# A change to a kernel

A Trainium2 kernel in raw Bass. Each change is traced through the code before it is run; then its result is given, and at the end why.

## The inputs

The reference program's inputs, by name, type and shape:

~~~text
L0_attn_u: float32 [4, 1024, 256]
L0_attn_Wq: float32 [256, 256]
L0_attn_bq: float32 [256]
L0_attn_Wk: float32 [256, 256]
L0_attn_bk: float32 [256]
L0_attn_Wv: float32 [256, 256]
L0_attn_bv: float32 [256]
L0_attn_ssm_k_kernel: float32 [256, 512]
L0_attn_ssm_k_D: float32 [256]
L0_attn_ssm_kernel: float32 [32, 512]
L0_attn_D: float32 [32]
L0_attn_Wo: float32 [256, 256]
L0_attn_bo: float32 [256]
L0_ffn_Wr: float32 [256, 8]
L0_ffn_W1: float32 [8, 256, 1024]
L0_ffn_W2: float32 [8, 1024, 256]
L0_c: float32 [4, 256]
L0_wmod: float32 [256, 1536]
~~~

## The kernel

This version passes the check below. Parts that the changes do not touch are left out, as marked.

~~~python
from contextlib import ExitStack, contextmanager
import numpy as np
import concourse.bass as bass
from concourse import mybir
ALU = mybir.AluOpType
ACT = mybir.ActivationFunctionType
AX = mybir.AxisListType
F32 = mybir.dt.float32
I32 = mybir.dt.int32
U32 = mybir.dt.uint32
F32R = mybir.dt.float32r
P = 128
B, L, D = 4, 1024, 256
TB = L // P
TILES = B * TB
DC = D // P
NJ = 8
HEADS = D // NJ
TAPS = 512
HALF = TAPS
FREQS = 2 * HALF
JT = FREQS // P
JR = JT // 2
JP = JT // 2
UNITS = 2 * B
COLS = D // 2
CT = HALF // P
BY_PARITY = (*range(0, CT, 2), *range(1, CT, 2))
OFFS = TAPS // P + 1
TOEP = OFFS * P
PAD = P + TAPS + P
# ... lines 32 to 34 left out
SLOTS = E * CAP
FC = F // P
BLOCKS = CAP // P
NB = (4, 3, 3)
# ... lines 39 to 44 stand in the diff
OUT_ROWS = TOKENS + CAP
LISTS = E * BLOCKS
REST = LISTS - BLOCKS
HALF_ROWS = TOKENS // 2
# ... lines 49 to 64 left out
def constants():
    block, parity, sample = np.meshgrid(np.arange(CT // 2), np.arange(2), np.arange(P), indexing="ij")
    t = (block * 2 * P + sample * 2 + parity).reshape(HALF, 1)
    m = np.arange(HALF // 2)[None, :]
    angle = 2 * np.pi * ((2 * m + 1) * t % (4 * HALF)) / (4 * HALF)
    forward = np.concatenate([np.cos(angle), -np.sin(angle)], axis=1).astype(np.float32)
# ... lines 71 to 89 left out
class Chain:
    def __init__(self, eng, sem):
        self.eng, self.sem, self.base, self.n = eng, sem, 0, 0
    def link(self, instruction):
        self.n += 1
        instruction.then_inc(self.sem, 1)
        self.eng.wait_ge(self.sem, self.base + self.n)
# ... lines 97 to 104 left out
def adaln_block(nc, u, w_qkv, b_all, k_taps, kD, ssm, sD, w_out, Wr, W1, W2, cT, wmod, K, out):
    with ExitStack() as ctx:
        def sb(name, shape, dt=F32):
            return ctx.enter_context(nc.sbuf_tensor(name, shape, dt))
        def sem(name):
            return ctx.enter_context(nc.semaphore(name))
        qkv = sb("qkv", [P, TILES, WIDE])
        qkv_at = nc.sbuf_base - 4 * TILES * WIDE
        arena = sb("arena", [P, ARENA])
# ... lines 114 to 116 left out
        ps = ctx.enter_context(nc.psum_tensor("ps", [P, 8, BANK], F32))
# ... lines 118 to 120 left out
        def parts_at(name, starts, shape):
            return [nc.alloc_sbuf_tensor_at(f"{name}_{part}", shape, F32R, offset=arena_at + 4 * start)
                    for start, part in zip(starts, ("high", "low"))]
        def region(start, size):
            return arena[:, start:start + size]
        R1, R2, FT, IT, KK0, WO0, WQ0, MA0, BI0, T0 = (
            0, 4096, 8192, 12288, 16384, 18432, 18944, 20480, 22528, 23552)
        idle = region(R2 + 2048, 512)
        kkT = region(MA0 + PAD, 1024).rearrange("p (c e) -> p c e", c=CT)
        kk_parity = region(T0 + 1024, 2048)
        wmod_a = region(T0 + 1024, DC * 2 * D).rearrange("p (c n) -> p c n", c=DC)
        wmod_b = region(IT, DC * 4 * D).rearrange("p (c n) -> p c n", c=DC)
        ssm_pad = region(T0 + 3072, PAD)
        mod_row = region(MA0 + PAD, 4 * D)
        kD_row = region(MA0 + PAD + 4 * D, D)
        clamp_a, clamp_b = (region(KK0 + 3328 + D * i, D) for i in range(2))
        x_buf = [region(R1 + 2048 * i, 2048).rearrange("p (t d) -> p t d", t=TB) for i in range(2)]
        h_full = [region(T0 + BANK * i, BANK) for i in range(2)]
        hT_parts = [parts_at(f"hT{i}", (R2 + 2048 * i, (FT, IT)[i] + 2048), [P, DC, L]) for i in range(2)]
        wqkv_parts = [parts_at("wqkv0", (KK0, KK0 + 1536), [P, 3 * D]),
                      parts_at("wqkv1", (KK0 + 768, MA0), [P, 3 * D])]
        wqkvT = region(WQ0, 1536).rearrange("p (c n) -> p c n", c=DC)
        woT = region(WO0, 512).rearrange("p (c n) -> p c n", c=DC)
        bias = region(BI0, 1024)
# ... lines 145 to 159 stand in the diff
        x_again = [region(FT + 2048 * i, 2048).rearrange("p (t d) -> p t d", t=TB) for i in range(2)]
        yT = region(IT, 2048).rearrange("p (c t) -> p c t", c=DC)
        h2T = [region(start, 2048).rearrange("p (c t) -> p c t", c=DC) for start in (R1, R1 + 2048, IT + 2048, IT)]
        wo_gated = region(KK0, 4 * DC * D).rearrange("p (b c n) -> p b c n", b=B, c=DC)
        bo_gated = region(T0 + 3072, B * D).rearrange("p (b n) -> p b n", b=B)
        routing = region(MA0, 2048).rearrange("p (a t e) -> p a t e", a=8, t=TILES)
        logits, _, top_v, top_f, first, second, routed, slot_t = (routing[:, a] for a in range(8))
        both = routing[:, 4:6]
        probs = qkv[:, :, 3 * D:WIDE]
        gate_l = region(T0, 256)
        is_gt = region(T0 + 256, 256)
        is_eq = region(T0 + 512, 256)
        scan = region(T0 + 768, 256)
        rank = region(T0 + 1024, 256)
        keep = region(T0 + 1280, 256)
        ones_l = region(T0 + 1536, 256)
        junk = [region(T0 + start, 256) for start in (1792, 3072, 3328)]
        picked = region(T0 + 2048, 256).rearrange("p (t e) -> p t e", t=TILES)
        top_i = region(T0 + 2304, 256).bitcast(U32).rearrange("p (t e) -> p t e", t=TILES)
        gate_cols = region(T0 + 2816, 256).rearrange("p (r e b q) -> p r e b q", r=2, e=E, b=B)
        row_max, row_sum = (region(T0 + 2560 + TILES * i, TILES) for i in range(2))
        chosen = region(T0 + 2048, 512).rearrange("p (r t e) -> p r t e", r=2, t=TILES)
        slot = region(T0 + 2656, 64).rearrange("p (r t) -> p r t", r=2)
        slot_hi, slot_lo = (region(T0 + 1280 + 64 * i, 64).rearrange("p (r t) -> p r t", r=2) for i in range(2))
        code_rest, after_half, unused = (region(T0 + start, LISTS) for start in (1408, 1536, 1616))
        table = region(T0 + 3584, P + 2 * LISTS + TILES)
        lane, block_id, code, trash = (table[:, lo:hi] for lo, hi in (
            (0, P), (P, P + LISTS), (P + LISTS, P + LISTS + TILES), (P + LISTS + TILES, P + 2 * LISTS + TILES)))
        from_row, to_row = (region(T0 + 3904 + LISTS * i, LISTS).bitcast(U32) for i in range(2))
# ... lines 189 to 202 left out
        ident = sb("ident_sb", [P, P])
        group_ones = sb("group_ones_sb", [P, P])
# ... lines 205 to 228 left out
        count = sb("count", [P, 3])
        need = sb("need", [P, 1])
        row_total = sb("row_total", [P, 1])
        before = sb("before", [P, 1])
# ... lines 233 to 239 stand in the diff
        consts_in, c_in, w_qkv_in, kk_in, kD_in, ssm_in, wmod_in, bias_in, dft_in, idft_in = (
            sem(n) for n in ("consts_in", "c_in", "w_qkv_in", "kk_in", "kD_in", "ssm_in", "wmod_in",
                             "bias_in", "dft_in", "idft_in"))
        eps_set, exp_c, siluT_ready, modT_psum, modT_ready, mod_psum, mod_read, mod_ready, mod_out = (
            sem(n) for n in ("eps_set", "exp_c", "siluT_ready", "modT_psum", "modT_ready", "mod_psum", "mod_read",
                             "mod_ready", "mod_out"))
        ident_in, wo_in = sem("ident_in"), sem("wo_in")
        kkT_ready, kk_spec_psum, ssm_ready, ssm_out = (
            sem(n) for n in ("kkT_ready",
                             "kk_spec_psum", "ssm_ready", "ssm_out"))
        kk_copied = sem("kk_copied")
        x_in = [sem(f"x_in{i}") for i in range(2)]
        w_qkv_high, w_qkv_low, h_full_ready, hT_low = (
            sem(n) for n in ("w_qkv_high", "w_qkv_low", "h_full_ready", "hT_low"))
# ... lines 254 to 261 stand in the diff
            sem(n) for n in ("toep_high", "toep_low", "kv_ready", "kv_high", "kv_low", "mix_psum", "mix_read", "mod_d_in"))
        x_again_in = [sem(f"x_again_in{i}") for i in range(2)]
        wo_ready, head_summed, yT_psum, yT_ready, attn_psum, x2_ready, var2_ready, std2_ready = (
            sem(n) for n in ("wo_ready", "head_summed", "yT_psum", "yT_ready", "attn_psum", "x2_ready",
                             "var2_ready", "std2_ready"))
        bo_ready, x_ready = sem("bo_ready"), sem("x_ready")
        shift_ready, norm2_ready, h2_psum, h2_ready, h2T_psum, h2T_ready, logit_psum, logit_ready = (
            sem(n) for n in ("shift_ready", "norm2_ready", "h2_psum", "h2_ready", "h2T_psum", "h2T_ready",
                             "logit_psum", "logit_ready"))
        centred, exp_done, gate_ready, gateT_psum, count_ready, count_psum, slots_ready, slotT_psum = (
            sem(n) for n in ("centred", "exp_done", "gate_ready", "gateT_psum", "count_ready",
                             "count_psum", "slots_ready", "slotT_psum"))
        w_high, w_low, xeT_high, xeT_low, hid_high, hid_low = (
            sem(n) for n in ("w_high", "w_low", "xeT_high", "xeT_low", "hid_high", "hid_low"))
        waited, table_in, gates_out, rows_out, x2_out = (
            sem(n) for n in ("waited", "table_in", "gates_out", "rows_out", "x2_out"))
        lanes_ready, codes_ready, code_psum, rest_copied, from_ready, to_ready = (
            sem(n) for n in ("lanes_ready", "codes_ready", "code_psum", "rest_copied", "from_ready", "to_ready"))
        w_in = [sem(f"w_in{i}") for i in range(2)]
        xe_in = [sem(f"xe_in{g}") for g in range(GROUPS)]
        xeT_psum, hid_psum, ye_psum, ye_part, ye_sum, ye_ready = (
            sem(n) for n in ("xeT_psum", "hid_psum", "ye_psum", "ye_part", "ye_sum", "ye_ready"))
        added = [sem(f"added{i}") for i in range(RING)]
        modT_ps = ps[:, 0, 0:4 * DC * B].rearrange("p (m c b) -> p m c b", m=4, c=DC)
        tile_view = qkv[:, :, :].rearrange("p (t b) n -> p t b n", b=B)
        def rows_of(b, lo, hi):
            return tile_view[:, :, bass.ds(b, 1), lo:hi].rearrange("p t o n -> p t (o n)")
        def mod_of(table, b, m, shape):
            return table[:, bass.ds(b, 1), m, :].to_broadcast(shape)
        ALL = [P, TB, D]
# ... lines 292 to 300 stand in the diff
        kv_flat = [region(R1 + 2048 * i, 2048) for i in range(2)]
        def parity_tiles(v, parity):
# ... lines 303 to 308 stand in the diff
            even, odd = (parity_tiles(src, o) for o in range(2))
            nc.vector.tensor_tensor(dst[:, 0:JR // 2], even, odd, ALU.add)
            return nc.vector.tensor_tensor(dst[:, JR // 2:JR], even, odd, ALU.subtract)
# ... lines 312 to 319 stand in the diff
            link(nc.vector.scalar_tensor_tensor(s_im[:, :, 1], s_re[:, :, 0], sign[:, 0:1], s_im[:, :, 1], ALU.mult, ALU.add))
        def taps_of(unit):
            return (part[:, :, columns(unit)].unsqueeze(2).to_broadcast([P, JR, 2, COLS]) for part in (kk_real, kk_imag))
        def real_products(link, unit):
            k_re, k_im = taps_of(unit)
            nc.vector.tensor_tensor(t0, k_re, s_re, ALU.mult)
            link(nc.vector.tensor_tensor(t1, k_im, s_im, ALU.mult))
        def real_difference(link):
            link(nc.vector.tensor_tensor(t0, t0, t1, ALU.subtract))
        def imaginary_products(link, unit):
            k_re, k_im = taps_of(unit)
            nc.vector.tensor_tensor(t1, k_re, s_im, ALU.mult)
            link(nc.vector.tensor_tensor(s_re, k_im, s_re, ALU.mult))
# ... lines 333 to 344 stand in the diff
            if piece >= PIECES // 2:
                f = 2 * (piece - PIECES // 2)
                return w2_parts[q][:, part, f:f + 2]
# ... lines 348 to 355 left out
        def _(sp):
# ... lines 357 to 361 left out
            sp.dma_start(ident[:], K["ident"]).then_inc(ident_in, 16)
            sp.dma_start(wqkvT, w_qkv.rearrange("(c p) n -> p c n", p=P)).then_inc(w_qkv_in, 16)
            sp.dma_start(x_buf[1], u_tiles[1]).then_inc(x_in[1], 16)
            sp.dma_start(bias, b_all.to_broadcast([P, 4 * D])).then_inc(bias_in, 16)
# ... lines 366 to 371 left out
            for dst, name in ((sign, "sign"), (group_ones, "group_ones"),
# ... lines 373 to 375 left out
                sp.dma_start(dst[:], K[name]).then_inc(consts_in, 16)
            sp.dma_start(wr_sb[:], Wr.rearrange("(c p) e -> p c e", p=P)).then_inc(consts_in, 16)
# ... lines 378 to 381 left out
            sp.dma_start(idft, K["idft"].rearrange("(j p) t -> p j t", p=P)).then_inc(idft_in, 16)
            sp.wait_ge(mod_ready, 1)
            sp.dma_start(mod_dram[:, :], mod_row[0:B, :]).then_inc(mod_out, 16)
# ... lines 385 to 404 stand in the diff
                    load_toeplitz(h)
                if h == 1:
                    sp.dma_start(woT, w_out.rearrange("(c p) n -> p c n", p=P)).then_inc(wo_in, 16)
                    for b in range(B):
                        sp.dma_start(mod_d[:, b].rearrange("p m d -> p (m d)"),
                                     mod_dram[b:b + 1, :].to_broadcast([P, 4 * D])).then_inc(mod_d_in, 16)
                if h == 3:
                    sp.wait_ge(mod_d_in, 16 * B)
                if 4 <= h < 4 + B:
                    sp.dma_start(row_tiles[h - 4, :, :, 0:D],
                                 mod_d[:, h - 4, 3:4, :].to_broadcast(ALL)).then_inc(gates_out, 16)
# ... lines 416 to 424 left out
            for b in range(B):
# ... lines 426 to 431 left out
                sp.dma_start(out_tiles[b], tile_view[:, :, b, D:2 * D]).then_inc(x2_out, 16)
            for b in range(B):
# ... lines 434 to 438 left out
                sp.dma_start(row_tiles[b, :, :, D:ROW], tile_view[:, :, b, 2 * D:WIDE]).then_inc(rows_out, 16)
# ... lines 440 to 445 left out
        def _(pool):
# ... lines 447 to 452 left out
            nc.gpsimd.tensor_tensor(ssm_pad[0:HEADS, TOEP - 1:TOEP], ssm_pad[0:HEADS, TOEP - 1:TOEP], sD_sb[:],
# ... lines 454 to 457 left out
            for b in range(B):
                for g in range(4):
                    high, low = (hT_parts[b % 2][a][:, g % 2, g // 2 * BANK:(g // 2 + 1) * BANK] for a in range(2))
                    pool.wait_ge(hT_high, 4 * b + g + 1)
                    nc.gpsimd.tensor_tensor(low, h_full[g % 2], high.bitcast(F32), ALU.subtract).then_inc(hT_low, 1)
                    if b == 0 and g == 1:
# ... lines 464 to 470 stand in the diff
                    pool.wait_ge(toep_high, h + 1)
                    nc.gpsimd.tensor_tensor(toep_parts[s][1][:], backwards(toep_raw[s]), toep_parts[s][0][:].bitcast(F32),
                                            ALU.subtract).then_inc(toep_low, 1)
                    for g in range(4):
                        pool.wait_ge(kv_high, 4 * h + g + 1)
                        quarter = slice(512 * g, 512 * g + 512)
# ... lines 477 to 484 left out
            def gather(e, g):
                for j in range(FIRST_BLOCK[g], FIRST_BLOCK[g] + NB[g]):
                    column = e * BLOCKS + j
                    nc.gpsimd.indirect_dma_start(
                        qkv[:, 16 + j, D:WIDE], None, row_dram[:, :],
                        bass.IndirectOffsetOnAxis(ap=from_row[:, column:column + 1], axis=0)).then_inc(xe_in[g], 16)
            def add_rows(e, g):
                for j in range(FIRST_BLOCK[g], FIRST_BLOCK[g] + NB[g]):
# ... lines 493 to 497 left out
                    nc.gpsimd.indirect_dma_start(
                        out[:, :], bass.IndirectOffsetOnAxis(ap=to_row[:, column:column + 1], axis=0),
# ... lines 500 to 520 left out
        def _(act):
            def copy(dst, src):
                return nc.scalar.activation(dst, src, ACT.Copy)
# ... lines 524 to 539 left out
            def h_high(b, pieces=range(4)):
                for g in pieces:
                    half, dc = g // 2, g % 2
                    act.wait_ge(h_full_ready, 4 * b + g + 1)
                    copy(hT_parts[b % 2][0][:, dc, half * BANK:(half + 1) * BANK], h_full[g % 2]).then_inc(hT_high, 1)
# ... lines 545 to 549 left out
            for dc in range(DC):
                copy(wqkv_parts[dc][0][:], wqkvT[:, dc]).then_inc(w_qkv_high, 1)
# ... lines 552 to 557 left out
            for half in range(2):
                act.wait_ge(kk_spec_psum, half + 1)
                nc.scalar.activation(kk_parity[:, 1024 * half:1024 * half + 1024],
                                     ps[:, 2 * half:2 * half + 2].rearrange("p a n -> p (a n)"),
                                     ACT.Copy, scale=1.0 / HALF).then_inc(kk_copied, 1)
            h_high(2)
            normalize_x(3)
            h_high(3)
            def spec_out(unit):
                if unit >= 2:
# ... lines 568 to 589 stand in the diff
                    act.wait_ge(toep_in[s], 16 * hh + 16)
                    act.wait_ge(mix_psum, 4 * h + 1)
                    copy(toep_parts[s][0][:], backwards(toep_raw[s])).then_inc(toep_high, 1)
                    for g in range(4):
                        act.wait_ge(kv_ready, 4 * h + g + 1)
                        quarter = slice(512 * g, 512 * g + 512)
                        copy(kv_parts[s][0][:, quarter], kv_flat[s][:, quarter]).then_inc(kv_high, 1)
            def y_turned(b):
                for g in range(4):
                    act.wait_ge(yT_psum, 4 * b + g + 1)
                    copy(yT[:, g // 2, (g % 2) * BANK:(g % 2 + 1) * BANK], ps[:, g % 2]).then_inc(yT_ready, 1)
            def normalize(b):
# ... lines 602 to 604 left out
                for half in range(2):
                    for t in range(half * TB // 2, (half + 1) * TB // 2):
                        last = nc.scalar.activation(tile_view[:, t, b, 2 * D:3 * D], tile_view[:, t, b, D:2 * D], ACT.Identity,
                                                    scale=std[:, t:t + 1], bias=shift[:, t:t + 1])
                    last.then_inc(norm2_ready, 1)
            def h2_turned(b):
                for g in range(4):
                    half, dc = g // 2, g % 2
                    act.wait_ge(h2T_psum, 4 * b + g + 1)
                    nc.scalar.activation(h2T[b][:, dc, half * BANK:(half + 1) * BANK], ps[:, 2 + g % 2], ACT.Identity,
# ... lines 615 to 635 left out
            def weights_high(e, q, pieces):
                for piece in pieces:
                    copy(w_piece(q, 0, piece), raw_piece(q, piece)).then_inc(w_high, 1)
# ... lines 639 to 645 left out
            def turned(n):
                for dc in range(DC):
                    act.wait_ge(xeT_psum, n + 1)
                    copy(xeT_parts[0][dc], ps[:, 6 + dc]).then_inc(xeT_high, 1)
            def groups(pair, ks):
                for k in ks:
# ... lines 652 to 665 left out
                    for t in range(NB[g]):
# ... lines 667 to 670 left out
                        nc.scalar.activation(y_sb[i], ps[:, 4 + (local + t) % 2, D:2 * D], ACT.Copy,
                                             scale=prob_rows[:, FIRST_BLOCK[g] + t, bass.ds(e, 1)]).then_inc(ye_part, 1)
# ... lines 673 to 678 left out
        def _(dve):
            chain = Chain(dve, chain_v)
            link = chain.link
            def tt(o, a, b_, op):
                return nc.vector.tensor_tensor(o, a, b_, op)
# ... lines 684 to 690 left out
            def finish_stats(b):
# ... lines 692 to 700 left out
                nc.vector.scalar_tensor_tensor(shift[:, first:TB], mean_var[:, first:TB, 0], -1.0, std[:, first:TB],
                                               ALU.mult, ALU.mult).then_inc(x_shift_ready, 1)
                dve.wait_ge(x_shift_ready, b + 1)
            def first_half_stats():
# ... lines 705 to 714 left out
                nc.vector.scalar_tensor_tensor(shift[:, 0:TB // 2], mean_var[:, 0:TB // 2, 0], -1.0, std[:, 0:TB // 2],
                                               ALU.mult, ALU.mult).then_inc(shift_half, 1)
                dve.wait_ge(shift_half, 1)
            def h_rows(b, pieces=range(4)):
                for g in pieces:
                    dc = g % 2
                    dve.wait_ge(hT_psum, 4 * b + g + 1)
                    if 4 * b + g >= 2:
                        dve.wait_ge(hT_low, 4 * b + g - 1)
                    nc.vector.tensor_scalar(h_full[g % 2], ps[:, g], modT[:, 2, dc, b:b + 1], modT[:, 0, dc, b:b + 1],
                                            ALU.mult, ALU.add).then_inc(h_full_ready, 1)
            def clamp(m):
                v = mod_row[0:B, m * D:(m + 1) * D]
                link(nc.vector.tensor_scalar(clamp_b[0:B, :], v, -1.0, None, ALU.mult))
                nc.vector.tensor_scalar(clamp_a[0:B, :], v, 0.0, 2.0, ALU.is_ge, ALU.mult)
                link(tt(clamp_b[0:B, :], clamp_b[0:B, :], v, ALU.max))
                nc.vector.tensor_scalar_max(clamp_b[0:B, :], clamp_b[0:B, :], 0.25)
                link(nc.vector.tensor_scalar_add(clamp_a[0:B, :], clamp_a[0:B, :], -1.0))
                link(tt(v, clamp_a[0:B, :], clamp_b[0:B, :], ALU.mult))
# ... lines 734 to 742 left out
            def taps_joined():
# ... lines 744 to 746 left out
                for dst, part in ((kk_real, real), (kk_imag, imag)):
                    last = join_parities(dst.unsqueeze(2), kk_parity_view[:, part])
                link(last)
            def qkv_rows(b, t):
                dve.wait_ge(qkv_psum, TB * b + t + 1)
                bank = 4 + 2 * (t % 2)
                tt(qkv[:, t * B + b, 0:3 * D], ps[:, bank:bank + 2].rearrange("p a n -> p (a n)")[:, 0:3 * D], bias[:, 0:3 * D],
                   ALU.add).then_inc(qkv_ready, 1)
            def qkv_out(b):
# ... lines 756 to 763 stand in the diff
                        h_rows(0, (2, 3))
                    if b == 0 and t == 2:
                        finish_stats(1)
                    if b == 2 and t == 1:
                        late_modulation()
                    qkv_rows(b, t)
# ... lines 770 to 772 left out
                        for i in range(2):
                            last = tile_stats(b + 2, 2 * (t - TB // 2) + i)
                if b + 2 < B:
# ... lines 776 to 782 stand in the diff
            nc.vector.memset(eps[:], EPS).then_inc(eps_set, 1)
            dve.wait_ge(exp_c, 1)
            link(nc.vector.tensor_scalar_add(c_exp[:], c_exp[:], 1.0))
            link(nc.vector.reciprocal(c_exp[:], c_exp[:]))
            tt(siluT[:], c_sb[:], c_exp[:], ALU.mult).then_inc(siluT_ready, 1)
# ... lines 788 to 798 left out
            tt(wqkv_parts[1][1][:], wqkvT[:, 1], wqkv_parts[1][0][:].bitcast(F32), ALU.subtract).then_inc(w_qkv_low, 1)
# ... lines 800 to 802 left out
            for b in range(B - 1):
                qkv_out(b)
                if b + 2 < B:
                    finish_stats(b + 2)
# ... lines 807 to 836 stand in the diff
                real_difference(link)
# ... lines 838 to 844 stand in the diff
                    k_i = qkv[:, tiles, bass.ds(h * NJ + 2 * D, NJ)].unsqueeze(2).to_broadcast([P, 8, NJ, NJ])
                    v_j = qkv[:, tiles, bass.ds(h * NJ + D, NJ)].unsqueeze(3).to_broadcast([P, 8, NJ, NJ])
                    tt(kv_buf[s][:, tiles], k_i, v_j, ALU.mult).then_inc(kv_ready, 1)
            def gate_and_sum(h, s):
                for g in range(4):
                    tiles = slice(8 * g, 8 * g + 8)
                    q_i = qkv[:, tiles, bass.ds(h * NJ, NJ)].unsqueeze(2).to_broadcast([P, 8, NJ, NJ])
                    dve.wait_ge(mix_psum, 4 * h + g + 6)
                    tt(qy[g], ps[:, 4 * s + g].rearrange("p (t j i) -> p t j i", t=8, i=NJ), q_i,
                       ALU.mult).then_inc(mix_read, 1)
                    dve.wait_ge(mix_read, 4 * h + g + 1 + 8)
# ... lines 856 to 863 stand in the diff
                    products(hh * 2 + s + 2, s)
            dve.wait_ge(mod_d_in, 16 * B)
            dve.wait_ge(wo_in, 16)
            tt(bo_gated, bias[:, 3 * D:4 * D].unsqueeze(1).to_broadcast([P, B, D]), mod_d[:, :, 0, :], ALU.mult).then_inc(bo_ready, 1)
            gate_and_sum(HEADS - 2, 0)
            for b in range(B):
                tt(wo_gated[:, b], woT, mod_d[:, b, 0:1, :].to_broadcast([P, DC, D]), ALU.mult).then_inc(wo_ready, 1)
            gate_and_sum(HEADS - 1, 1)
            def add_bias(b):
                dve.wait_ge(bo_ready, 1)
                dve.wait_ge(x_again_in[b % 2], 16 * (b // 2 + 1))
                tt(x_again[b % 2], x_again[b % 2], bo_gated[:, b:b + 1, :].to_broadcast(ALL), ALU.add).then_inc(x_ready, 1)
            def residual(b):
# ... lines 877 to 879 left out
                tt(rows_of(b, D, 2 * D), att, x_again[b % 2], ALU.add).then_inc(x2_ready, 1)
# ... lines 881 to 883 left out
                for t in range(TB):
                    last = nc.vector.bn_stats(stats[:, t, :], tile_view[:, t, b, D:2 * D])
# ... lines 886 to 892 left out
                nc.vector.scalar_tensor_tensor(shift[:], mean_var[:, :, 0], -1.0, std[:], ALU.mult, ALU.mult).then_inc(shift_ready, 1)
# ... lines 894 to 897 left out
            def centre_logits(b):
# ... lines 899 to 903 left out
                tt(row, row, greatest.unsqueeze(2).to_broadcast(ROUTES), ALU.subtract).then_inc(centred, 1)
# ... lines 905 to 972 left out
            nc.vector.tensor_tensor_scan(scan, ones_l, is_eq, 0.0, ALU.mult, ALU.add).then_inc(count_ready, 1)
# ... lines 974 to 983 left out
            nc.vector.scalar_tensor_tensor(rank, scan, before[:], keep, ALU.add, ALU.mult).then_inc(slots_ready, 1)
            dve.wait_ge(slotT_psum, 1)
            for par in range(2):
                dst = slot_t.rearrange("p (q r b) e -> p q r b e", r=2, b=B)[:, :, par]
# ... lines 988 to 997 left out
            def mark_codes(dst, r, lo, hi):
# ... lines 999 to 1001 left out
                tt(dst, dst.bitcast(F32), code.unsqueeze(2).to_broadcast(shape), ALU.mult).then_inc(codes_ready, 1)
            def mark_lanes(r, c):
                if r:
                    dst, shape = lane_second[:, 4 * c:4 * c + 4], [P, 4, 2, P]
                    lanes = lane.unsqueeze(1).unsqueeze(1).to_broadcast(shape)
                    slots = slot_lo[:, 1, 8 * c:8 * c + 8].rearrange("p (t o) -> p t o", o=2).unsqueeze(3).to_broadcast(shape)
                else:
                    dst, shape = lane_first[:, 8 * c:8 * c + 8], [P, 8, P]
                    lanes = lane.unsqueeze(1).to_broadcast(shape)
                    slots = slot_lo[:, 0, 8 * c:8 * c + 8].unsqueeze(2).to_broadcast(shape)
                tt(dst, lanes, slots, ALU.is_equal).then_inc(lanes_ready, 1)
# ... lines 1013 to 1019 left out
            def weights_low(pieces):
                for piece in pieces:
                    dve.wait_ge(w_high, piece + 1)
                    tt(w_piece(0, 1, piece), raw_piece(0, piece), w_piece(0, 0, piece).bitcast(F32), ALU.subtract).then_inc(w_low, 1)
# ... lines 1024 to 1035 left out
            def turned(n):
                for dc in range(DC):
                    dve.wait_ge(xeT_high, DC * n + dc + 1)
                    tt(xeT_parts[1][dc], ps[:, 6 + dc], xeT_parts[0][dc].bitcast(F32), ALU.subtract).then_inc(xeT_low, 1)
# ... lines 1040 to 1046 left out
            def groups(pair, ks):
                for k in ks:
# ... lines 1049 to 1059 left out
                    for t in range(NB[g]):
                        i, block = (local + t) % RING, FIRST_BLOCK[g] + t
                        dve.wait_ge(ye_part, kb + t + 1)
                        nc.vector.scalar_tensor_tensor(y_sb[i], ps[:, 4 + (local + t) % 2, 0:D], prob_rows[:, block, bass.ds(e, 1)],
                                                       y_sb[i], ALU.mult, ALU.add).then_inc(ye_sum, 1)
                        dve.wait_ge(ye_sum, kb + t + 1)
                        tt(y_sb[i], y_sb[i], gate_rows[:, block], ALU.mult).then_inc(ye_ready, 1)
# ... lines 1067 to 1074 left out
        def _(pe):
            mm, transpose = nc.tensor.matmul, nc.tensor.transpose
# ... lines 1077 to 1110 left out
            def h_transposes(b, pieces=range(4)):
# ... lines 1112 to 1120 left out
                for g in pieces:
                    half, dc = g // 2, g % 2
                    if b >= 1:
                        pe.wait_ge(h_full_ready, 4 * (b - 1) + g + 1)
                    for t in range(4):
                        last = transpose(ps[:, g, t * P:(t + 1) * P],
                                         x_buf[b % 2][:, half * 4 + t, dc * P:(dc + 1) * P], ident[:])
                    last.then_inc(hT_psum, 1)
            def qkv_products(b, tiles):
                pe.wait_ge(hT_low, 4 * b + 2 * (tiles[0] // (TB // 2)) + 2)
                for tb in tiles:
                    bank = 4 + 2 * (tb % 2)
                    if b >= 1 or tb >= 2:
                        pe.wait_ge(qkv_ready, TB * b + tb - 1)
                    in_order = slice(tb * P, (tb + 1) * P)
                    every_other = slice(tb // 2 * 2 * P + tb % 2, tb // 2 * 2 * P + 2 * P, 2)
                    for lo, hi, times in ((0, 512, in_order), (512, 768, every_other)):
                        for dc in range(DC):
                            for i, (a, x) in enumerate(PASSES):
                                last = mm(ps[:, bank + lo // BANK, 0:hi - lo], hT_parts[b % 2][a][:, dc, times],
                                          wqkv_parts[dc][x][:, lo:hi], start=dc == 0 and i == 0, stop=dc == DC - 1 and i == 2)
                    last.then_inc(qkv_psum, 1)
# ... lines 1143 to 1148 stand in the diff
                pe.wait_ge(qkv_ready, TB * (b + 1))
                pe.wait_ge(h_full_ready, 4 * B)
                for j in range(JP):
                    pe.wait_ge(spec_ready, JP * unit + j + 1)
                    for parity in range(2):
                        for c in range(parity, CT, 2):
                            e = slice(2 * D + columns(unit).start, 2 * D + columns(unit).stop)
                            halves = tile_view[:, c::CT, b, e]
                            last = mm(ps[:, j, parity * D:(parity + 1) * D].rearrange("p (h e) -> p h e", h=2),
                                      dft[:, c, j * P:(j + 1) * P], halves, start=c == parity, stop=c == CT - 2 + parity)
                    last.then_inc(spec_psum, 1)
            def inverse(unit):
                pe.wait_ge(qkv_ready, TB * B)
                for i, c in enumerate(BY_PARITY):
                    if i % 2 == 0:
                        pe.wait_ge(fold_ready[i // 2], unit + 1)
# ... lines 1165 to 1171 stand in the diff
                    qkv_products(0, range(1))
                    h_transposes(0, (2, 3))
                    qkv_products(0, range(1, TB // 2))
                else:
# ... lines 1176 to 1197 stand in the diff
                    pe.wait_ge(toep_low, h + 1)
                    for g in range(4):
                        pe.wait_ge(kv_low, 4 * h + g + 1)
                        pe.wait_ge(mix_read, 4 * h + g + 1)
# ... lines 1202 to 1206 left out
                        for n, (o, lo) in enumerate(steps):
                            cnt = (2 * g + 2 - lo) * B
                            src = slice((lo - o) * B * 64, (lo - o) * B * 64 + cnt * 64)
                            for i, (a, x) in enumerate(PASSES):
                                last = mm(ps[:, 4 * s + g, (lo - 2 * g) * B * 64:BANK],
# ... lines 1212 to 1214 left out
            def y_transposes(b):
                for g in range(4):
# ... lines 1217 to 1221 left out
                    for t in range(4):
                        tb = (g % 2) * 4 + t
                        last = transpose(ps[:, g % 2, t * P:(t + 1) * P],
                                         tile_view[:, tb, b, (g // 2) * P:(g // 2 + 1) * P], ident[:])
# ... lines 1226 to 1238 left out
            def h2_transposes(b):
                if 1 <= b < B - 1:
                    pe.wait_ge(logit_ready, b)
                for g in range(4):
                    half, dc = g // 2, g % 2
                    if dc == 0:
                        pe.wait_ge(norm2_ready, 2 * b + half + 1)
# ... lines 1246 to 1284 left out
            for i in range(BITS // 2):
                pe.wait_ge(count_ready, i + 1)
                mm(ps[:, 1, 0:3], group_ones[:], count[:], start=True, stop=True).then_inc(count_psum, 1)
                rows_back(i + 1)
            pe.wait_ge(count_ready, BITS // 2 + 1)
            mm(ps[:, 1, 0:1], group_ones[:], count[:, 0:1], start=True, stop=True).then_inc(count_psum, 1)
            for n in (2, 3):
                pe.wait_ge(count_ready, BITS // 2 + n)
                mm(ps[:, 1, 0:1], group_before[:], row_total[:], start=True, stop=True).then_inc(count_psum, 1)
# ... lines 1294 to 1394 left out
~~~

## The check

Each version is built for the chip and then run in the instruction-level simulator with its race detector on. The run must end, and the outputs must be finite and agree with the reference within bounds. A version can fail by a data race, a semaphore race, a deadlock, NaN or inf, wrong values, a read of memory that it has not written, or a refusal by the build. The simulator fills memory that was never written with NaN and refuses most reads of bytes that still belong to an earlier tile.

## Change 1, to the kernel above

~~~diff
--- before.py
+++ after.py
@@ -39,6 +39,7 @@
 GROUPS = len(NB)
 FIRST_BLOCK = tuple(sum(NB[:g]) for g in range(GROUPS))
 RING = 4
+FILL_FIRST, FILL_HEADS = 4, 24
 PAIRS = (E - 2) // 2
 WIDE = 3 * D + E
 ROW = 2 * D + E
@@ -145,15 +146,15 @@
         dft = region(FT, 2048).rearrange("p (c m) -> p c m", c=CT)
         idft = region(IT, 2048).rearrange("p (j t) -> p j t", j=JP)
         kk_real, kk_imag = (region(start, 1024).rearrange("p (j e) -> p j e", j=JR) for start in (KK0 + 2304, T0 + 3072))
-        parity_spec = [region(start, 2048).rearrange("p (j h e) -> p j h e", j=JT, h=2) for start in (R2, FT + 2048)]
+        parity_spec = [region(start, 2048).rearrange("p (j h e) -> p j h e", j=JT, h=2) for start in (T0 + 1024, R2, FT + 2048)]
         spec = region(R1, 2048).rearrange("p (j h e) -> p j h e", j=JT, h=2)
         folded = [[region(start + 1024 * parity, 1024).rearrange("p (j h e) -> p j h e", j=JP, h=2) for parity in range(2)]
-                  for start in (T0 + 1024, IT + 2048)]
+                  for start in (T0 + 1024, IT + 2048, KK0)]
         tmp = [region(R1 + 2048 + 1024 * i, 1024).rearrange("p (j h e) -> p j h e", j=JR, h=2) for i in range(2)]
         k_stage = region(R2 + 2048, 2048).rearrange("p (c e) -> p c e", c=TB)
         kv_buf = [region(R1 + 2048 * i, 2048).rearrange("p (t j i) -> p t j i", t=TILES, i=NJ) for i in range(2)]
         kv_parts = [parts(f"kv{i}", FT + 4096 * i, [P, 2048]) for i in range(2)]
-        toep_raw = [region(WQ0 + TOEP * i, TOEP) for i in range(2)]
+        toep_raw = [region(start, TOEP) for start in (KK0 + 3328, MA0 + 2 * TOEP)]
         toep_parts = [parts(f"toep{i}", start, [P, TOEP]) for i, start in enumerate((KK0, MA0))]
         qy = [region(T0 + 512 * g, 512).rearrange("p (t j i) -> p t j i", t=2 * B, i=NJ) for g in range(4)]
         mod_d = region(R2, 4096).rearrange("p (b m d) -> p b m d", b=B, m=4)
@@ -233,7 +234,6 @@
         mod_dram = nc.dram_tensor("mod_scratch", [B, 4 * D], F32)
         ssm_dram = nc.dram_tensor("ssm_scratch", [HEADS, PAD], F32)
         row_dram = nc.dram_tensor("row_scratch", [TOKENS, ROW], F32)
-        stage_done = [sem(f"stage{k}_done") for k in range(8)]
         chain_v, chain_g = sem("vector_chain"), sem("gpsimd_chain")
         idle_set, x_half_in, var_half, std_half, shift_half, h_half, wmod_late_in = (
             sem(n) for n in ("idle_set", "x_half_in", "var_half", "std_half", "shift_half", "h_half", "wmod_late_in"))
@@ -254,8 +254,9 @@
         var_ready, std_ready, x_shift_ready, h_ready, hT_psum, hT_high, qkv_psum, qkv_ready = (
             sem(n) for n in ("var_ready", "std_ready", "x_shift_ready", "h_ready", "hT_psum", "hT_high", "qkv_psum",
                              "qkv_ready"))
-        spec_psum, spec_ready, parity_used, conv_psum, conv_ready, k_turned = (
-            sem(n) for n in ("spec_psum", "spec_ready", "parity_used", "conv_psum", "conv_ready", "k_turned"))
+        spec_psum, spec_ready, parity_used, conv_psum, conv_ready = (
+            sem(n) for n in ("spec_psum", "spec_ready", "parity_used", "conv_psum", "conv_ready"))
+        k_turned = [sem(f"k_turned{i}") for i in range(2)]
         fold_ready = [sem(f"fold_ready{parity}") for parity in range(2)]
         toep_in = [sem(f"toep_in{i}") for i in range(2)]
         toep_high, toep_low, kv_ready, kv_high, kv_low, mix_psum, mix_read, mod_d_in = (
@@ -292,9 +293,6 @@
         u_tiles = u.rearrange("b (t p) d -> b p t d", p=P)
         out_tiles = out[0:TOKENS, :].rearrange("(b t p) d -> b p t d", p=P, t=TB)
         row_tiles = row_dram[:, :].rearrange("(b t p) d -> b p t d", p=P, t=TB)
-        def stage_end(eng, k):
-            eng.drain().then_inc(stage_done[k], 1)
-            eng.wait_ge(stage_done[k], 5)
         def backwards(v):
             last = v[:, v.shape[1] - 1:v.shape[1]]
             return bass.AP(last.tensor, last.offset, [last.ap[0], [-1, v.shape[1]]])
@@ -303,6 +301,8 @@
             return v.rearrange("p (j o) h e -> p o j h e", o=2)[:, parity]
         kk_parity_view = kk_parity.rearrange("p (j h e) -> p j h e", j=JT, h=1)
         real, imag = slice(0, JR), slice(JR, JT)
+        def spectrum_of(unit):
+            return parity_spec[0 if unit == 0 else 1 + unit % 2]
         def columns(unit):
             return slice(unit % 2 * COLS, unit % 2 * COLS + COLS)
         def join_parities(dst, src):
@@ -312,8 +312,8 @@
         s_re, s_im, t0, t1 = spec[:, real], spec[:, imag], tmp[0], tmp[1]
         def joined_spectrum(dve, link, unit):
             dve.wait_ge(spec_ready, JP * unit + JP + 4)
-            join_parities(s_re, parity_spec[unit % 2][:, real])
-            link(join_parities(s_im, parity_spec[unit % 2][:, imag]))
+            join_parities(s_re, spectrum_of(unit)[:, real])
+            link(join_parities(s_im, spectrum_of(unit)[:, imag]))
             dve.sem_inc(parity_used, 1)
         def turned_half(link):
             nc.vector.scalar_tensor_tensor(s_re[:, :, 1], s_im[:, :, 0], sign[:, 1:2], s_re[:, :, 1], ALU.mult, ALU.add)
@@ -333,12 +333,12 @@
         def imaginary_sum(link):
             link(nc.vector.tensor_tensor(s_im, t1, s_re, ALU.add))
         def folded_product(dve, link, unit):
-            if unit >= 2:
-                dve.wait_ge(conv_psum, CT * (unit - 1))
+            if unit >= 3:
+                dve.wait_ge(conv_psum, CT * (unit - 2))
             for parity, op in enumerate((ALU.add, ALU.subtract)):
                 for part, v in enumerate((t0, s_im)):
                     j = part * JP // 2
-                    last = nc.vector.tensor_tensor(folded[unit % 2][parity][:, j:j + JP // 2], v[:, 0:JP // 2], v[:, JP // 2:JP], op)
+                    last = nc.vector.tensor_tensor(folded[unit % 3][parity][:, j:j + JP // 2], v[:, 0:JP // 2], v[:, JP // 2:JP], op)
                 link(last)
                 dve.sem_inc(fold_ready[parity], 1)
         def w_piece(q, part, piece):
@@ -385,20 +385,20 @@
             def load_toeplitz(h):
                 shifted = bass.AP(ssm_dram, h * PAD, [[1, P], [1, TOEP]])
                 sp.dma_start(toep_raw[h % 2], shifted).then_inc(toep_in[h % 2], 16)
-            with sp.Fori(0, B) as b:
-                for parity in range(2):
-                    sp.wait_ge(conv_ready, 2 * CT * b + 2 * CT + (parity + 1) * CT // 2)
-                    for half in range(2):
-                        dst = tile_view[parity::2, half::2, bass.ds(b, 1), 2 * D:3 * D].rearrange("p t o n -> p t (o n)")
-                        sp.dma_start(dst, k_stage[half * P // 2:(half + 1) * P // 2, parity::2]).then_inc(k_turned, 16)
             sp.wait_ge(ssm_out, 16)
             sp.wait_ge(mod_out, 16)
             sp.wait_ge(consts_in, 16 * 8)
-            sp.wait_ge(fold_ready[1], UNITS)
             load_toeplitz(0)
             load_toeplitz(1)
-            sp.wait_ge(k_turned, 64 * (B + 1))
-            stage_end(sp, 1)
+            for unit in range(UNITS):
+                e = slice(2 * D + columns(unit).start, 2 * D + columns(unit).stop)
+                for parity in range(2):
+                    sp.wait_ge(conv_ready, CT * unit + CT + (parity + 1) * CT // 2)
+                    for half in range(2):
+                        sp.dma_start(tile_view[parity::2, half::2, unit // 2, e],
+                                     k_stage[half * P // 2:(half + 1) * P // 2, parity::2, columns(unit)]).then_inc(k_turned[unit % 2], 16)
+            for i in range(2):
+                sp.wait_ge(k_turned[i], 64 * B)
             for h in range(HEADS):
                 if h >= 2:
                     sp.wait_ge(toep_low, h - 1)
@@ -464,7 +464,6 @@
                         pool.wait_ge(kk_in, 16)
                         pool.wait_ge(kD_in, 16)
                         nc.gpsimd.tensor_tensor(kkT[0:1, 0, :], kkT[0:1, 0, :], kD_row[0:1, :], ALU.add).then_inc(kkT_ready, 1)
-            stage_end(pool, 1)
             with pool.Fori(0, HEADS // 2) as hh:
                 for s in range(2):
                     h = hh * 2 + s
@@ -568,22 +567,21 @@
                     act.wait_ge(parity_used, unit - 1)
                 for j in range(JP):
                     act.wait_ge(spec_psum, JP * unit + j + 1)
-                    copy(parity_spec[unit % 2][:, 2 * j:2 * j + 2],
+                    copy(spectrum_of(unit)[:, 2 * j:2 * j + 2],
                          ps[:, j].rearrange("p (o h e) -> p o h e", o=2, h=2)).then_inc(spec_ready, 1)
             def conv_out(unit):
                 for i, c in enumerate(BY_PARITY):
                     act.wait_ge(conv_psum, CT * unit + i + 1)
-                    if i == 0 and unit % 2 == 0:
-                        act.wait_ge(k_turned, 32 * unit + 64)
+                    if i == 0 and unit >= 2:
+                        act.wait_ge(k_turned[unit % 2], 64 * (unit // 2))
                     copy(k_stage[:, c::CT, columns(unit)],
                          ps[:, 4 + c, 0:D].rearrange("p (h e) -> p h e", h=2)).then_inc(conv_ready, 1)
-            for unit in range(3):
+            for unit in range(4):
                 spec_out(unit)
             for unit in range(UNITS):
                 conv_out(unit)
-                if unit + 3 < UNITS:
-                    spec_out(unit + 3)
-            stage_end(act, 1)
+                if unit + 4 < UNITS:
+                    spec_out(unit + 4)
             with act.Fori(0, HEADS // 2) as hh:
                 for s in range(2):
                     h = hh * 2 + s
@@ -756,8 +754,11 @@
                 for t in range(TB):
                     if b == 2 and t == 2:
                         clamp(GA - 2)
-                    if b == 2 and t == 6:
+                    if b == 2 and t == 3:
                         clamp(GB - 2)
+                    if b == 2 and t == TB - 1:
+                        dve.wait_ge(consts_in, 16 * 8)
+                        joined_spectrum(dve, link, 0)
                     if t == TB // 2 and b + 1 < B:
                         h_rows(b + 1)
                     if b == 0 and t == 1:
@@ -776,7 +777,6 @@
                     link(last)
             nc.vector.memset(idle, 0.0).then_inc(idle_set, 1)
             dve.sem_inc(spec_ready, 4)
-            dve.sem_inc(k_turned, 64)
             dve.sem_inc(conv_ready, CT)
             dve.sem_inc(mix_read, 8)
             dve.sem_inc(mix_psum, 5)
@@ -807,30 +807,25 @@
                 if b == 1:
                     taps_joined()
             dve.sem_inc(mod_ready, 1)
-            dve.wait_ge(consts_in, 16 * 8)
-            qkv_rows(B - 1, 0)
-            joined_spectrum(dve, link, 0)
-            qkv_rows(B - 1, 1)
             turned_half(link)
-            qkv_rows(B - 1, 2)
             real_products(link, 0)
-            qkv_rows(B - 1, 3)
             real_difference(link)
             imaginary_products(link, 0)
             imaginary_sum(link)
             folded_product(dve, link, 0)
-            qkv_rows(B - 1, 4)
-            qkv_rows(B - 1, 5)
-            joined_spectrum(dve, link, 1)
-            qkv_rows(B - 1, 6)
-            turned_half(link)
-            qkv_rows(B - 1, 7)
-            real_products(link, 1)
-            real_difference(link)
-            imaginary_products(link, 1)
-            imaginary_sum(link)
-            folded_product(dve, link, 1)
-            for unit in range(2, UNITS):
+            for unit, t in ((1, 0), (2, TB // 2)):
+                qkv_rows(B - 1, t)
+                joined_spectrum(dve, link, unit)
+                qkv_rows(B - 1, t + 1)
+                turned_half(link)
+                qkv_rows(B - 1, t + 2)
+                real_products(link, unit)
+                qkv_rows(B - 1, t + 3)
+                real_difference(link)
+                imaginary_products(link, unit)
+                imaginary_sum(link)
+                folded_product(dve, link, unit)
+            for unit in range(3, UNITS):
                 joined_spectrum(dve, link, unit)
                 turned_half(link)
                 real_products(link, unit)
@@ -838,7 +833,10 @@
                 imaginary_products(link, unit)
                 imaginary_sum(link)
                 folded_product(dve, link, unit)
-            stage_end(dve, 1)
+            def first_products(h, b):
+                k_i = tile_view[:, :, b, h * NJ + 2 * D:(h + 1) * NJ + 2 * D].unsqueeze(2).to_broadcast([P, TB, NJ, NJ])
+                v_j = tile_view[:, :, b, h * NJ + D:(h + 1) * NJ + D].unsqueeze(3).to_broadcast([P, TB, NJ, NJ])
+                return tt(kv_buf[h][:, b::B], k_i, v_j, ALU.mult)
             def products(h, s):
                 for g in range(4):
                     tiles = slice(8 * g, 8 * g + 8)
@@ -856,8 +854,15 @@
                     dve.sem_inc(waited, 1)
                     nc.vector.tensor_reduce(qkv[:, tiles, bass.ds(h * NJ, NJ)],
                                             qy[g], AX.X, ALU.add).then_inc(head_summed, 1)
-            products(0, 0)
-            products(1, 1)
+            for b in range(B - 1):
+                for i in range(2):
+                    dve.wait_ge(k_turned[i], 64 * (b + 1))
+                for h in range(2):
+                    first_products(h, b)
+            for i in range(2):
+                dve.wait_ge(k_turned[i], 64 * B)
+            for h in range(2):
+                first_products(h, B - 1).then_inc(kv_ready, 4)
             with dve.Fori(0, HEADS // 2 - 1) as hh:
                 for s in range(2):
                     gate_and_sum(hh * 2 + s, s)
@@ -1143,6 +1148,8 @@
             pe.wait_ge(ident_in, 16)
             pe.wait_ge(modT_ready, 2)
             h_transposes(0, (0, 1))
+            for _ in range(FILL_FIRST):
+                mm(ps[:, 7, :], idle[:, 0:P], idle, start=True, stop=True)
             pe.wait_ge(w_qkv_low, 2)
             def forward(unit):
                 b = unit // 2
@@ -1165,7 +1172,7 @@
                     pe.wait_ge(conv_ready, CT * unit + i + 1)
                     for j in range(JP):
                         last = mm(ps[:, 4 + c, 0:D].rearrange("p (h e) -> p h e", h=2), idft[:, j, c * P:(c + 1) * P],
-                                  folded[unit % 2][c % 2][:, j], start=j == 0, stop=j == JP - 1)
+                                  folded[unit % 3][c % 2][:, j], start=j == 0, stop=j == JP - 1)
                     last.then_inc(conv_psum, 1)
             for b in range(B):
                 if b == 0:
@@ -1176,22 +1183,29 @@
                     qkv_products(b, range(TB // 2))
                 if b + 1 < B:
                     h_transposes(b + 1)
+                if b == B - 2:
+                    qkv_products(b, range(TB // 2, TB - 2))
+                    forward(0)
+                    qkv_products(b, range(TB - 2, TB))
+                    forward(1)
+                    continue
                 if b == B - 1:
-                    forward(1)
+                    forward(2)
                 qkv_products(b, range(TB // 2, TB))
                 if b == 0:
                     taps_spectrum()
                 if b == 1:
                     late_modulation()
-                if b == B - 2:
-                    forward(0)
-            forward(2)
+            forward(3)
             pe.wait_ge(idft_in, 16)
             for unit in range(UNITS):
                 inverse(unit)
-                if unit + 3 < UNITS:
-                    forward(unit + 3)
-            stage_end(pe, 1)
+                if unit + 4 < UNITS:
+                    forward(unit + 4)
+            pe.wait_ge(spec_ready, JP * UNITS + 4)
+            pe.wait_ge(consts_in, 16 * 8)
+            for _ in range(FILL_HEADS):
+                mm(ps[:, 0, 0:P], group_ones[:], ident[:], start=True, stop=True)
             with pe.Fori(0, HEADS // 2) as hh:
                 for s in range(2):
                     h = hh * 2 + s
~~~

### Trace

1. The hunks, in order.
   - FILL constants are added: 4 and 24.
   - Buffers: `parity_spec` gains a first entry at T0+1024, `folded` a third at KK0, and `toep_raw` moves to KK0+3328 and MA0+1280.
   - `stage_done` and `stage_end` go, on all engines.
   - `k_turned` becomes a pair.
   - `spectrum_of(unit)` picks entry 0 for unit 0, else `1 + unit % 2`.
   - `folded_product` uses `unit % 3` and waits on conv only from unit 3.
   - SP loads the Toeplitz rows earlier and issues the k turns per unit.
   - Act runs four `spec_out` ahead.
   - DVE does clamp earlier and `joined_spectrum(0)` at b=2, t=7. It interleaves units 1 and 2 with the b=3 rows and adds `first_products`.
   - PE gets filler matmuls on banks 7 and 0, moves `forward(0)` inside b=2, and runs four forwards ahead.

2. Addresses in fp32 words: R1 0, R2 4096, FT 8192, IT 12288, KK0 16384, WO0 18432, WQ0 18944, MA0 20480, BI0 22528, T0 23552. TAPS=512 gives TOEP=640 and PAD=768; CT=4, JP=4, UNITS=8.

3. `toep_raw`. Slot 0 is 19712..20352. Does it meet the clamp buffers (from KK0+3328 = 19712) or `kk_real` (18688..19712)? `kk_real` ends exactly where it starts, so the dropped `fold_ready[1]` wait is no longer needed. The clamps end in `link` before `mod_ready`, and SP has `sp.wait_ge(mod_out, 16)`. Slot 1 is 21760..22400, over `mod_row` (21248..22272). The same wait closes that, because the DMA has then read `mod_row`. `toep_parts[1]` starts at 20480; two parts of 640 placed back to back would end at 21760, though `parts` itself is left out.

4. `parity_spec[0]`, T0+1024..T0+3072, lies on `kk_parity`. Act writes it in `spec_out(0)` after `h_high(3)`, which waits for `h_full_ready` 13 to 16. DVE raises these at b=2, t=4, after `taps_joined` and its `link(last)` at b=1. Ordered. `folded[0]` covers the same bytes, but DVE has joined unit 0 with a link by then.

5. Units 1 and 2. Unit 1 goes to FT+2048, the low part of hT slot 0, last used by b=2. `forward(1)` follows `qkv_products(b, range(TB - 2, TB))` on PE, and the Trainium skill's TensorE page says matmuls start and complete in program order, so `spec_psum` for unit 1 comes after those reads. Unit 2 goes to R2, hT slot 0's high part, and comes later still.

6. Deadlock around b=2, t=7? DVE waits `spec_ready` at JP+4 = 8: four preset increments and four from `spec_out(0)`. PE's `forward(0)` needs `qkv_ready` 8, `h_full_ready` 16 (raised at t=4) and `spec_ready` 1 to 4 (preset). PE then takes tile 6 at `qkv_ready` 21 and tile 7 at 22, both raised before DVE's t=7. No cycle.

7. `folded[unit % 3]`, each entry 2048 words. Entry 2, KK0..18432, covers the split qkv weights. Unit 2 writes it after `qkv_rows(B - 1, t + 3)` with t=4, that is row 7, which waits for `qkv_psum` 32. All qkv matmuls are over, so entry 2 is safe. Entry 1 is IT+2048..IT+4096. Who else holds those bytes? `parts_at(f"hT{i}", (R2 + 2048 * i, (FT, IT)[i] + 2048), [P, DC, L])` with i=1 puts the low part of slot 1 at IT+2048, of size DC*L = 2048. It is the very same range, and b=3 uses slot 1.

8. When does DVE write entry 1? The loop's first trip is (unit 1, t=0): row 0, `joined_spectrum(1)`, row 1, turned half, row 2, real products, row 3, difference, imaginary parts, `folded_product(dve, link, 1)`. Row 3 waits `qkv_psum` at 24+3+1 = 28, so only tiles 0 to 3 of b=3 are known done. Before the change this product followed `qkv_rows(B - 1, 7)`.

9. What does PE still read? At b=3 its order is `qkv_products(b, range(TB // 2))`, `forward(2)`, then `qkv_products(b, range(TB // 2, TB))`. The latter reads `hT_parts[b % 2][a][:, dc, times]` for both parts over PASSES; that tuple is left out, but `hT_low` is produced for these products alone. Tile 4 needs `qkv_ready` 27 (row 2) and tile 5 needs 28 (row 3). Tile 6 needs 29, raised by row 4, which DVE issues only after `folded_product(1)`.

10. Does anything hold DVE until tiles 4 and 5 have read? `folded_product` waits on `conv_psum` only for `unit >= 3`. The `joined_spectrum(1)` wait is `spec_ready` 12, from `spec_out(1)`, whose matmuls PE issued back in b=2. The links order only DVE with itself. In the other direction, tile 4 waits for row 2 and tile 5 for row 3, not for the product. So the DVE write and PE's reads of tiles 4 and 5 are unordered. For tiles 6 and 7 the order is fixed the wrong way: entry 1's two 1024-word halves cover dc 0 and dc 1 completely, so those tiles multiply folded spectra in place of the low residual.

11. The remaining places.
    - PE head matmuls on banks 4 to 7 against Act's `conv_out`: `pe.wait_ge(toep_low, h + 1)` depends on `toep_high`, which Act raises after its last conv copy.
    - FILL_HEADS on bank 0: preceded by `spec_ready` 36, so Act has read the bank.
    - FILL_FIRST on bank 7: reads `idle`. The wait on `idle_set` is in left-out lines.
    - `k_turned[i]`: four DMAs of 16 per unit give 64, and Act waits 64 times `unit // 2`; the counts agree.
    - `first_products` raises `kv_ready` by 4 per head, matching four waits per head.
    - `mod_d` over `k_stage`: SP waits for both `k_turned` at 256 first.

12. Weighing: one fault remains, the early write of `folded[1]` over hT slot 1's low part. It exists on every schedule. On a chip, wrong values in tiles 6 and 7 would also follow, but the unordered pair with tiles 4 and 5 comes first in the program, and the race detector should report it during the run. The forecast is a data race in SBUF between DVE's `folded_product(1)` and PE's qkv matmuls of the last batch.

Verdict before the run: it fails with a data race (chance of passing: 4 in 100).

### Result

The version failed with a data race.

~~~text
RaceCondition: Single-core race (core 0)
WRITE(arena) without proper synchronization with prior op READ(hT1_low_54) which is PE instruction #496, but this WRITE is only synchronized with PE instructions through #477.
Prior Instruction I-4982 :  PE Matmult out=[dt.float32@ps_set+2048:[[4096, 128], [1, 512]]] in=[dt.float32r@wqkv0_high_55_set:[[768, 128], [1, 512]], dt.float32r@hT1_low_54_set+512:[[2048, 128], [1, 128]]] start_tensor_calc=False stop_tensor_calc=False tile_size=(128, 128) tile_position=(0, 0) 
Current Instruction I-2573 : DVE TensorTensor out=[dt.float32@arena_set+14848:[[27648, 128], [1, 512]]] in=[dt.float32@arena_set+1024:[[27648, 128], [1, 512]], dt.float32@arena_set+1536:[[27648, 128], [1, 512]]] op=AluOpType.add  update:S[vector_chain]++1
~~~

## Trying a fix

Steps 8 to 10 found it. The DVE write at 14848 is IT+2048+512, the `s_im` part of `folded[1][0]`; `hT1_low`+512 is tile 4's first sample, which PE #496 reads. The repair must put all eight rows of b=3 before `folded_product(1)`.

~~~diff
--- before.py
+++ after.py
@@ -814,17 +814,20 @@
             imaginary_sum(link)
             folded_product(dve, link, 0)
-            for unit, t in ((1, 0), (2, TB // 2)):
-                qkv_rows(B - 1, t)
-                joined_spectrum(dve, link, unit)
-                qkv_rows(B - 1, t + 1)
-                turned_half(link)
-                qkv_rows(B - 1, t + 2)
-                real_products(link, unit)
-                qkv_rows(B - 1, t + 3)
-                real_difference(link)
-                imaginary_products(link, unit)
-                imaginary_sum(link)
-                folded_product(dve, link, unit)
-            for unit in range(3, UNITS):
+            qkv_rows(B - 1, 0)
+            joined_spectrum(dve, link, 1)
+            qkv_rows(B - 1, 1)
+            turned_half(link)
+            qkv_rows(B - 1, 2)
+            real_products(link, 1)
+            qkv_rows(B - 1, 3)
+            real_difference(link)
+            qkv_rows(B - 1, 4)
+            imaginary_products(link, 1)
+            qkv_rows(B - 1, 5)
+            imaginary_sum(link)
+            qkv_rows(B - 1, 6)
+            qkv_rows(B - 1, 7)
+            folded_product(dve, link, 1)
+            for unit in range(2, UNITS):
                 joined_spectrum(dve, link, unit)
                 turned_half(link)
~~~

Row 7 waits for `qkv_psum` 32, so every read of `hT1_low` precedes the write of `folded[1]`, and of the weights under `folded[2]`. PE's tiles 4 to 7 wait only for rows, so no cycle arises; unit 2 joins the later loop, where `spec_ready` 16 is reachable without it. The remaining risk is a second fault hidden behind this one, in the removed `stage_end` barriers or in left-out lines. The later orderings traced from printed lines hold, so passing is likely. Chance of passing: 82 in 100.

The patched version passed the check.

The run confirms that with row 7 ahead of `folded_product(1)` the race is gone and the outputs agree; the patched version was not run on a chip. The patch cures the fault. It gives up interleaving unit 2 with rows 4 to 7, and unit 1's product between rows 3 and 4. Storage for that product outside `hT_parts[1]`, proven free, would keep both. The "must" above is too strict: tile 7 needs `qkv_ready` 30, so only rows 0 to 5 have to stand ahead of the product, provided that DVE also waits for `qkv_psum` 32 before it. Nor do PE's tiles 4 to 7 wait only for rows: they also stand behind PE's wait for `hT_low` 16 and `forward(2)`, and neither of these needs the product. No run tested the other hunks alone.

## Why change 1 failed

The rule is from code and message: a write by one engine needs a wait, direct or through others, proving another engine's earlier reads of those bytes over. The Trainium skill's overview says engines synchronize only through semaphores. Before the change, all eight rows of the last batch stood ahead of the product, and their last wait covered every read of the low residual. A chip would be harmed too (not run): for tile 6 the residual is already overwritten when it is read.

The trace in hindsight. The forecast was right. Steps 7 to 10 decided it. The message confirms tile 4. Tile 5's pair and the wrong order for tiles 6 and 7 follow from the code, and no run shows them.

Step 7 is too broad where it says that entry 2 "covers the split qkv weights". KK0..18432 holds both high parts and 512 of 768 words of `wqkv0`'s low part (17920..18688); `wqkv1`'s low part lies at MA0. The ordering there still holds.

Step 3's end of `toep_parts[1]` rested on the left-out `parts`. Step 3 also missed that slot 1 runs over `kD_row` (22272..22400), which Pool reads before it raises `kkT_ready`; the wait for that semaphore is in left-out lines, and the patched run reported no race there. Step 11 left `idle_set` open; the patched version leaves `FILL_FIRST` untouched and passes in the simulator.

To carry over. When a write is moved ahead of waits that it used to follow, as this product was moved ahead of the later `qkv_psum` waits, recount which reads the waits still ahead of it prove finished, and compare the addresses it writes with every operand that the remaining instructions of other engines read, under any name.
